# Retention transformer layer with SwiGLU and capacity-limited top-2 mixture of experts

A Trainium2 kernel in raw Bass, and a series of changes to it. Each change is traced through the code, then its result is given.

The kernel handles 4096 tokens in G = 8 groups of 512, and `steps` pipelines them so that step s runs attention for group s, the feed-forward part and routing for group s - 1, and the embedding and first norm for group s + 1. `hres` and `a` are double-buffered by group parity, while `hf`, `pl` and the PSUM banks are reused every step. Each engine runs its own instruction stream, and hand-overs are counting semaphores; inside `steps` nearly every awaited value is computed from the step number, a register expression inside `Fori`. `experts` then runs 32 experts, loading weights and slots two deep and adding the weighted results into `out` by accumulating scatter DMAs. The helper `wait` emits one `wait_ge`, or nothing for a constant of 0 or less, and `wait_apart` adds an increment of `passed` behind it when the value is a register.

## The inputs

The reference program's inputs, by name, type and shape:

~~~text
x: int32 [4, 1024]
L0_tok_emb_table: float32 [50257, 256]
L0_attn_norm1_w: float32 [256]
L0_attn_norm1_b: float32 [256]
L0_attn_wq: float32 [256, 256]
L0_attn_bq: float32 [256]
L0_attn_wk: float32 [256, 256]
L0_attn_bk: float32 [256]
L0_attn_wv: float32 [256, 256]
L0_attn_bv: float32 [256]
L0_attn_wg: float32 [256, 256]
L0_attn_bg: float32 [256]
L0_attn_wo: float32 [256, 256]
L0_attn_bo: float32 [256]
L0_attn_gn_w: float32 [256]
L0_attn_gn_b: float32 [256]
L0_attn_norm2_w: float32 [256]
L0_attn_norm2_b: float32 [256]
L0_attn_w_in: float32 [256, 1364]
L0_attn_b_in: float32 [1364]
L0_attn_w_out: float32 [682, 256]
L0_attn_b_out: float32 [256]
L0_ffn_gate_w: float32 [256, 32]
L0_ffn_gate_b: float32 [32]
L0_ffn_w1: float32 [32, 256, 1024]
L0_ffn_b1: float32 [32, 1024]
L0_ffn_w2: float32 [32, 1024, 256]
L0_ffn_b2: float32 [32, 256]
~~~

## The kernel

This version passes the check below. Parts that the changes do not touch are left out, as marked.

~~~python
import concourse.bass as bass
from concourse import mybir
from contextlib import ExitStack
import numpy as np
f32 = mybir.dt.float32
bf16 = mybir.dt.bfloat16
i32 = mybir.dt.int32
u32 = mybir.dt.uint32
ALU = mybir.AluOpType
ACT = mybir.ActivationFunctionType
AX = mybir.AxisListType
P = 128
B, S, D = 4, 1024, 256
T = B * S
KD = D // P
H, HD = 16, 16
J = 4
GT = J * P
G = T // GT
HID = 682
NH = -(-HID // P)
HW = [min(P, HID - n * P) for n in range(NH)]
E, F, C = 32, 1024, 308
MF = F // P
SP_ = 104
SJ = 3
CP = SP_ * SJ
ROW = D + 2
EPS = 1e-5
DUMP = CP
V_N1W, V_N1B, V_BQ, V_BK, V_BG, V_GNW, V_GNB, V_N2W, V_N2B = range(0, 18, 2)
V_BU = 18
V_BGL = V_BU + NH
V_ALL = V_BGL + NH
K_PE = 0
K_Q = K_PE + 8 * D
K_K = K_Q + KD * P
K_BD = K_K + KD * P
K_CAUSAL = K_BD + KD * P
K_ID = K_CAUSAL + P
K_STRICT = K_ID + P
K_IOTA = K_STRICT + P
K_TOK = K_IOTA + E
K_PAR = K_TOK + 8
K_ALL = K_PAR + 2
# ... lines 46 to 70 left out
def build(nc, idx, emb, consts, empty, vecs, rows, wq, wk, wv, wg, wo, w_in, w_out, gate_w, gate_b, w1, b1, w2, b2,
          out, xe):
    ctx = ExitStack()
    with ctx:
        def sb(name, shape, dt=f32):
            return ctx.enter_context(nc.sbuf_tensor(name, shape, dt))
        def sem(name):
            return ctx.enter_context(nc.semaphore(name))
# ... lines 79 to 140 left out
        def tiny(n):
            off[0] += n
            return small[:, off[0] - n:off[0]]
# ... lines 144 to 156 left out
        bank = [ctx.enter_context(nc.psum_tensor(f"bank{n}", [P, 512], f32)) for n in range(8)]
# ... lines 158 to 163 left out
        h_set, stats_h, ve_h_set, va_h_set, r1_set, r2_set, a_set, an_set, abo_set = (
            sem(n) for n in ("h_set", "stats_h", "ve_h_set", "va_h_set", "r1_set", "r2_set", "a_set", "an_set", "abo_set"))
        xT_full, xT_taken = sem("xT_full"), sem("xT_taken")
        qk_full, qk_taken = sem("qk_full"), sem("qk_taken")
# ... lines 168 to 180 left out
        u_full, u_taken, g_full, prod_set = sem("u_full"), sem("u_taken"), sem("g_full"), sem("prod_set")
        hx_add, hx_set = sem("hx_add"), sem("hx_set")
        o_full, hf_set, out_done = sem("o_full"), sem("hf_set"), sem("out_done")
        stats_3, ve_3_set, r_3_set, xt_set = (sem(n) for n in ("stats_3", "ve_3_set", "r_3_set", "xt_set"))
        xtT_full, xtT_taken = sem("xtT_full"), sem("xtT_taken")
        lg_full, lg_taken = sem("lg_full"), sem("lg_taken")
# ... lines 187 to 190 left out
        scattered = sem("scattered")
        bn = sem("bn")
        w1_in = [sem(f"w1_in{n}") for n in range(2)]
        w2_in = [sem(f"w2_in{n}") for n in range(2)]
# ... lines 195 to 197 left out
        y_full, y_taken = sem("y_full"), sem("y_taken")
        yt_full, yt_taken = sem("yt_full"), sem("yt_taken")
        added = sem("added")
        block = ctx.enter_context(nc.Block())
        def wait(eng, s, n):
            if isinstance(n, int) and n <= 0:
                return
            eng.wait_ge(s, n)
        def wait_apart(eng, s, n):
            wait(eng, s, n)
            if not isinstance(n, int):
                eng.sem_inc(passed, 1)
        def steps(eng, step):
            step(0, 0, True, False, True, 0)
            with eng.Fori(0, (G - 2) // 2) as i:
                for r in range(2):
                    step(i * 2 + (1 + r), (1 + r) % 2, True, True, True, i + r)
            step(G - 1, 1, True, True, False, G // 2 - 1)
            step(G, 0, False, True, False, G // 2)
        def experts(eng, part):
            part(0, 0, True, False, 1)
            part(1, 1, False, False, 1)
            with eng.Fori(0, (E - 4) // 2) as i:
                for r in range(2):
                    part(i * 2 + (2 + r), r, False, False, i + 2)
            part(E - 2, 0, False, False, E // 2)
            part(E - 1, 1, False, True, E // 2)
        @block.sync
        def _(sp):
            sp.dma_start(const[:, :], consts).then_inc(in_small, 16)
            sp.dma_start(vec[:, :], vecs).then_inc(in_small, 16)
            sp.dma_start(row[:, :, :], rows.partition_broadcast(P)).then_inc(in_small, 16)
            sp.dma_start(gb[:, :], gate_b.partition_broadcast(P)).then_inc(in_small, 16)
            sp.dma_start(Gw[:, :, :], gate_w.rearrange("(k p) n -> p k n", p=P)).then_inc(in_small, 16)
# ... lines 232 to 239 left out
            sp.dma_start(xe.rearrange("(e p j) n -> p e (j n)", e=E, p=SP_),
                         emptyrow[:, :].unsqueeze(1).to_broadcast([SP_, E, SJ * ROW])).then_inc(slots_empty, 16)
            sp.dma_start(B1[:, :, :], b1).then_inc(in_moe, 16)
            sp.dma_start(B2[:, :, :], b2).then_inc(in_moe, 16)
# ... lines 244 to 246 left out
            out_g = out[0:T, :].rearrange("(g j p) d -> g p j d", j=J, p=P)
            def step(s, par, first, second, ahead, seq):
                if second:
                    wait(sp, hf_set, 2 * s)
                    sp.dma_start(out_g[s - 1], hf[:, :, :]).then_inc(out_done, 16)
            steps(sp, step)
            sp.dma_start(out[T:T + DUMP, :].rearrange("(p j) d -> p (j d)", p=SP_), emptyrow[:, 0:SJ * D]).then_inc(out_done, 16)
            sp.wait_ge(scattered, 16 * 2 * J * G)
            xe_e = xe.rearrange("(e p j) n -> e p j n", e=E, p=SP_)
            def part(e, b, first, last, n):
                if first:
                    for x in range(2):
                        sp.dma_start(xr[x], xe_e[x]).then_inc(xr_in[x], 16)
                    return
                if last:
                    return
                wait(sp, y_full, 2 * e)
                sp.dma_start(W1[1 - b][:, :, :], w1[e + 1]).then_inc(w1_in[1 - b], 16)
                sp.dma_start(W2[1 - b][:, :, :], w2[e + 1]).then_inc(w2_in[1 - b], 16)
                wait(sp, added, 16 * SJ * e)
                sp.dma_start(xr[1 - b], xe_e[e + 1]).then_inc(xr_in[1 - b], 16)
            experts(sp, part)
            sp.wait_ge(out_done, 16 * (G + 1))
        @block.gpsimd
        def _(pool):
            pool.memset(half[:, :], -0.5).then_inc(consts_set, 1)
            pool.memset(euler[:, :], float(np.e)).then_inc(consts_set, 1)
            pool.memset(ones[:, :], 1.0).then_inc(consts_set, 1)
            pool.memset(oacc[:, :], 0.0).then_inc(consts_set, 1)
            pool.wait_ge(consts_set, 4)
            pool.wait_ge(in_small, 16 * 5)
            def gather(g):
                wait_apart(pool, h_set, g)
                pool.dma_start(idxg[:, :], idx[g]).then_inc(idx_in, 16)
                wait_apart(pool, idx_in, 16 * (g + 1))
                for j in range(J):
                    pool.indirect_dma_start(emb_in[:, j, :], None, emb,
                                            bass.IndirectOffsetOnAxis(ap=idxg[:, j:j + 1], axis=0)).then_inc(emb_landed, 16)
            def head(g, par):
                wait_apart(pool, emb_landed, 16 * J * (g + 1))
                pool.tensor_tensor(hres[par][:, :, :], emb_in[:, :, :], pe_tab[:, J * par:J * par + J, :],
                                   ALU.add).then_inc(h_set, 1)
            def head_roots(g, par):
                wait_apart(pool, stats_h, g + 1)
                pool.tensor_scalar(ve_h, mv_h[:, :, 1], EPS, None, ALU.add).then_inc(ve_h_set, 1)
                wait_apart(pool, ve_h_set, g + 1)
                pool.tensor_tensor(r1, ve_h, half[:, 0:J], ALU.pow).then_inc(r1_set, 1)
                wait_apart(pool, r1_set, g + 1)
                pool.tensor_tensor(va_h, r1, r1, ALU.mult).then_inc(va_h_set, 1)
                wait_apart(pool, va_h_set, 3 * g + 1)
                pool.tensor_tensor(va_h, va_h, mv_h[:, :, 1], ALU.mult).then_inc(va_h_set, 1)
                wait_apart(pool, va_h_set, 3 * g + 2)
                pool.tensor_scalar(va_h, va_h, EPS, None, ALU.add).then_inc(va_h_set, 1)
                wait_apart(pool, va_h_set, 3 * g + 3)
                pool.tensor_tensor(r2, va_h, half[:, 0:J], ALU.pow).then_inc(r2_set, 1)
            def a_plus_bo(g, par):
                wait_apart(pool, an_set, g + 1)
                pool.tensor_tensor(a[par][:, :, :], a[par][:, :, :],
                                   row[:, 1, :].unsqueeze(1).to_broadcast([P, J, D]), ALU.add).then_inc(abo_set, 1)
            gather(0)
            head(0, 0)
            head_roots(0, 0)
            a_plus_bo(0, 0)
            def step(s, par, first, second, ahead, seq):
                p = s - 1
                if ahead:
                    gather(s + 1)
                if second:
                    wait_apart(pool, wo_taken, 2 * s)
                    wait_apart(pool, out_done, 16 * p)
                    wait_apart(pool, xt_set, p)
                    pool.tensor_tensor(hf[:, :, :], hres[1 - par][:, :, :], a[1 - par][:, :, :], ALU.add).then_inc(hx_add, 1)
                    wait_apart(pool, hx_add, s)
                    pool.tensor_tensor(hf[:, :, :], hf[:, :, :], row[:, 2, :].unsqueeze(1).to_broadcast([P, J, D]),
                                       ALU.add).then_inc(hx_set, 1)
                if ahead:
                    head(s + 1, 1 - par)
                    head_roots(s + 1, 1 - par)
                if first:
                    for n in range(2):
                        if n == 1 and ahead:
                            a_plus_bo(s + 1, 1 - par)
                        wait_apart(pool, gvar_set, 2 * s + n + 1)
                        gv = gvar[:, 32 * n:32 * n + 32]
                        pool.tensor_scalar(gv, gv, 1.0 / HD, EPS, ALU.mult, ALU.add).then_inc(gve_set, 1)
                        wait_apart(pool, gve_set, 2 * s + n + 1)
                        pool.tensor_tensor(grst[:, 32 * n:32 * n + 32], gv, half[:, 0:32], ALU.pow).then_inc(grst_set, 1)
                if second:
                    wait_apart(pool, stats_3, s)
                    pool.tensor_scalar(ve_3, mv_3[:, :, 1], EPS, None, ALU.add).then_inc(ve_3_set, 1)
                    wait_apart(pool, ve_3_set, s)
                    pool.tensor_tensor(r_3, ve_3, half[:, 0:J], ALU.pow).then_inc(r_3_set, 1)
                    wait_apart(pool, dl_set, s)
                    pool.tensor_tensor(ed, euler[:, :], dl, ALU.pow).then_inc(ed_set, 1)
                if first:
                    wait_apart(pool, stats_2, s + 1)
                    pool.tensor_scalar(ve_2, mv_2[:, :, 1], EPS, None, ALU.add).then_inc(ve_2_set, 1)
                    wait_apart(pool, ve_2_set, s + 1)
                    pool.tensor_tensor(r_2, ve_2, half[:, 0:J], ALU.pow).then_inc(r_2_set, 1)
                if second:
                    if isinstance(s, int) and s == 1:
                        pass
                    pool.wait_ge(slots_empty, 16)
                    wait_apart(pool, slot_set, s)
                    wait_apart(pool, wt_set, s)
                    for j in range(J):
                        for k in range(2):
                            pool.indirect_dma_start(
                                xe, bass.IndirectOffsetOnAxis(ap=slot[:, 2 * j + k:2 * j + k + 1], axis=0),
                                pl[:, j, k, :], None, bounds_check=E * CP - 1, oob_is_err=False).then_inc(scattered, 16)
            steps(pool, step)
            def part(e, b, first, last, n):
                if first:
                    pool.wait_ge(out_done, 16 * (G + 1))
                wait_apart(pool, added, 16 * SJ * e)
                for j in range(SJ):
                    if j == 0:
                        wait_apart(pool, yt_taken, 2 * (e + 1))
                    pool.indirect_dma_start(
                        out, bass.IndirectOffsetOnAxis(ap=xr[b][:, j, D:D + 1].bitcast(i32), axis=0),
                        yw[:, j, :], None, compute_op=ALU.add).then_inc(added, 16)
            experts(pool, part)
            pool.wait_ge(added, 16 * SJ * E)
        @block.scalar
        def _(act):
            act.wait_ge(in_small, 16 * 5)
            def vcol(n):
                return vec[:, n:n + 1]
            def normed(g, par):
                wait(act, a_set, g + 1)
                wait(act, r2_set, g + 1)
                for j in range(J):
                    last = act.activation(an[:, j, :], a[par][:, j, :], ACT.Copy, scale=r2[:, j:j + 1])
                last.then_inc(an_set, 1)
            def xT(g):
                for k in range(KD):
                    wait(act, xT_full, KD * g + k + 1)
                    act.activation(xnT[:, k, :], bank[6 + k][:, :], ACT.Identity,
                                   scale=vcol(V_N1W + k), bias=vcol(V_N1B + k)).then_inc(xT_taken, 1)
            normed(0, 0)
            xT(0)
            def step(s, par, first, second, ahead, seq):
                p = s - 1
                def u(j):
                    if not second:
                        return
                    wait(act, u_full, NH * p + j + 1)
                    wait(act, prod_set, NH * p + max(j - 1, 0))
                    w = HW[j]
                    act.activation(su[0:w, j % 2, :], bank[4][0:w, :], ACT.Silu,
                                   bias=vec[0:w, V_BU + j:V_BU + j + 1]).then_inc(u_taken, 1)
                def take_ret(c):
                    if not first:
                        return
                    wait(act, ret_full, J * s + c + 1)
                    if c == 0:
                        wait(act, gn_set, 2 * s)
                    act.activation(ret[:, c, :], bank[6][:, 0:D], ACT.Copy).then_inc(ret_taken, 1)
                def squares(n):
                    if not first:
                        return
                    wait(act, xc_set, 2 * s + n + 1)
                    wait(act, gvar_set, 2 * s + n)
                    act.activation(sq[:, :, :], ret[:, 2 * n:2 * n + 2, :], ACT.Square).then_inc(sq_set, 1)
                if second:
                    for k in range(KD):
                        wait(act, x2T_full, KD * p + k + 1)
# ... lines 414 to 437 left out
                take_ret(3)
                if ahead:
                    normed(s + 1, 1 - par)
                u(5)
                squares(1)
                if first:
                    for m in range(KD):
                        wait(act, gnT_full, KD * s + m + 1)
                        act.activation(gnT[:, m, :], bank[m][:, :], ACT.Identity,
                                       scale=vcol(V_GNW + m), bias=vcol(V_GNB + m)).then_inc(gnT_taken, 1)
                if second:
                    for k in range(KD):
                        wait(act, xtT_full, KD * p + k + 1)
                        act.activation(xtT[:, k, :], bank[4 + k][:, :], ACT.Copy).then_inc(xtT_taken, 1)
                if ahead:
                    xT(s + 1)
            steps(act, step)
            act.wait_ge(in_moe, 32)
            def part(e, b, first, last, n):
                def take_x(e, b):
                    for k in range(KD):
                        wait(act, xeT_full, KD * e + k + 1)
                        act.activation(xeT[b][:, k, :], bank[4 + k][:, 0:CP], ACT.Copy).then_inc(xeT_taken, 1)
                if first:
                    take_x(0, 0)
                for m in range(MF):
                    wait(act, h1_full, MF * e + m + 1)
                    if m == 0:
                        wait(act, y_full, KD * e)
                    act.activation(heT[:, m, :], bank[m % 2][:, 0:CP], ACT.Gelu,
                                   bias=B1_e(act, e, m)).then_inc(h1_taken, 1)
                if not last:
                    take_x(e + 1, 1 - b)
            def B1_e(act, e, m):
                return B1[:, :, :].rearrange("p e m -> p (e m)")[:, bass.ds(e * MF + m, 1)]
            experts(act, part)
        @block.vector
        def _(dve):
            dve.wait_ge(in_small, 16 * 5)
            dve.tensor_copy(strict[:, :], const[:, K_STRICT:K_IOTA]).then_inc(strict_set, 1)
            dve.tensor_copy(tokf[:, :], tok0).then_inc(strict_set, 1)
            dve.wait_ge(consts_set, 4)
            def stats(x, st, mv, done, n_bn):
                for j in range(J):
                    last = dve.bn_stats(st[:, j, :], x[:, j, :])
                last.then_inc(bn, 1)
                wait_apart(dve, bn, n_bn)
                for j in range(J):
                    last = dve.bn_aggr(mv[:, j, :], st[:, j, :])
                last.then_inc(done, 1)
            def bn_count(s, first, second, ahead, which):
                n = 1 + (3 * s - 1 if not (isinstance(s, int) and s == 0) else 0)
                if isinstance(s, int) and s == G:
                    n = 1 + 3 * s - 2
                order = [ahead, second, first]
                return n + sum(order[:which + 1])
            def head_stats(g, par, n_bn):
                wait(dve, h_set, g + 1)
                stats(hres[par], st_h, mv_h, stats_h, n_bn)
            def head_norm(g, par):
                wait(dve, r1_set, g + 1)
                wait(dve, hx_add, g - 1)
                for j in range(J):
                    last = dve.tensor_scalar(a[par][:, j, :], hres[par][:, j, :], mv_h[:, j, 0:1], r1[:, j:j + 1],
                                             ALU.subtract, ALU.mult)
                last.then_inc(a_set, 1)
            head_stats(0, 0, 1)
            head_norm(0, 0)
            def step(s, par, first, second, ahead, seq):
                p = s - 1
                def glu(j):
                    if not second:
                        return
                    w = HW[j]
                    wait(dve, g_full, NH * p + j + 1)
                    wait(dve, u_taken, NH * p + j + 1)
                    dve.scalar_tensor_tensor(prodT[0:w, j, :], bank[5][0:w, :], vec[0:w, V_BGL + j:V_BGL + j + 1],
                                             su[0:w, j % 2, :], ALU.add, ALU.mult).then_inc(prod_set, 1)
                def mask(c):
                    if not first:
                        return
                    for q in range(4):
                        wait(dve, sc_full, 16 * s + 4 * c + q + 1)
                        dve.tensor_tensor(sm[:, q, :, :], bank[q][:, :].rearrange("p (h n) -> p h n", h=4),
                                          causal.unsqueeze(1).to_broadcast([P, 4, P]), ALU.mult).then_inc(sc_masked, 1)
                def next_state(c):
                    if not first:
                        return
                    wait(dve, kv_full, J * s + c + 1)
                    if par == 0 and c == 0:
                        dve.tensor_tensor(state[:, :], bank[7][:, 0:D], bd_tab, ALU.mult).then_inc(state_set, 1)
                        return
                    dve.tensor_tensor(stmp[:, :], bank[7][:, 0:D], state[:, :], ALU.add).then_inc(kv_added, 1)
                    dve.wait_ge(kv_added, seq * 7 + (4 * par + c))
                    dve.tensor_tensor(state[:, :], stmp[:, :], bd_tab, ALU.mult).then_inc(state_set, 1)
                def gn_mean(n):
                    if not first:
                        return
                    r4 = ret[:, 2 * n:2 * n + 2, :].rearrange("p j (h d) -> p (j h) d", h=H)
                    gs = gsum[:, 32 * n:32 * n + 32]
                    wait(dve, ret_taken, J * s + 2 * n + 2)
                    dve.tensor_reduce(gs, r4, AX.X, ALU.add).then_inc(gsum_set, 1)
                    wait(dve, gsum_set, 2 * s + n + 1)
                    dve.scalar_tensor_tensor(r4, gs.unsqueeze(2).to_broadcast([P, 32, HD]), -1.0 / HD, r4,
                                             ALU.mult, ALU.add).then_inc(xc_set, 1)
                def gn_var(n):
                    if not first:
                        return
                    wait(dve, sq_set, 2 * s + n + 1)
                    if n == 0:
                        wait(dve, grst_set, 2 * s)
                    dve.tensor_reduce(gvar[:, 32 * n:32 * n + 32],
                                      sq[:, :, :].rearrange("p j (h d) -> p (j h) d", h=H), AX.X, ALU.add).then_inc(gvar_set, 1)
                if first:
                    for n in range(4):
                        w, m = n // 2, n % 2
                        wait(dve, qk_full, 4 * s + n + 1)
                        dve.scalar_tensor_tensor(
                            (qT, kT)[w][:, m, :].rearrange("p (j n) -> p j n", j=J),
                            bank[n][:, :].rearrange("p (j n) -> p j n", j=J),
                            vec[:, (V_BQ, V_BK)[w] + m:(V_BQ, V_BK)[w] + m + 1],
                            (q_tab, k_tab)[w][:, m, :].unsqueeze(1).to_broadcast([P, J, P]),
                            ALU.add, ALU.mult).then_inc(qk_taken, 1)
                    for i in range(2):
                        wait(dve, v_full, 2 * s + i + 1)
                        dve.tensor_tensor(v[:, 2 * i:2 * i + 2, :], bank[i][:, :].rearrange("p (j d) -> p j d", j=2),
                                          row[:, 0, :].unsqueeze(1).to_broadcast([P, 2, D]), ALU.add).then_inc(v_taken, 1)
                glu(0)
                mask(0)
                glu(1)
                if ahead:
                    head_stats(s + 1, 1 - par, bn_count(s, first, second, ahead, 0))
                next_state(0)
                mask(1)
                glu(2)
                next_state(1)
                mask(2)
                glu(3)
                gn_mean(0)
                next_state(2)
                mask(3)
                glu(4)
                gn_var(0)
                next_state(3)
                if ahead:
                    head_norm(s + 1, 1 - par)
                glu(5)
                gn_mean(1)
                gn_var(1)
                if second:
                    wait(dve, hx_set, s)
                    for i in range(2):
                        wait(dve, o_full, 2 * p + i + 1)
                        dve.tensor_tensor(hf[:, 2 * i:2 * i + 2, :], bank[4 + i][:, :].rearrange("p (j d) -> p j d", j=2),
                                          hf[:, 2 * i:2 * i + 2, :], ALU.add).then_inc(hf_set, 1)
                    dve.wait_ge(hf_set, 2 * s)
                    stats(hf, st_3, mv_3, stats_3, bn_count(s, first, second, ahead, 1))
                if first:
                    for n in range(2):
                        wait(dve, grst_set, 2 * s + n + 1)
                        dve.tensor_tensor(gn[:, 2 * n:2 * n + 2, :].rearrange("p j (h d) -> p (j h) d", h=H),
                                          ret[:, 2 * n:2 * n + 2, :].rearrange("p j (h d) -> p (j h) d", h=H),
                                          grst[:, 32 * n:32 * n + 32].unsqueeze(2).to_broadcast([P, 32, HD]),
                                          ALU.mult).then_inc(gn_set, 1)
                if second:
                    wait(dve, r_3_set, s)
                    wait(dve, scattered, 16 * 2 * J * p)
                    for j in range(J):
                        last = dve.tensor_scalar(pl[:, j, :, 0:D], hf[:, j, :].unsqueeze(1).to_broadcast([P, 2, D]),
                                                 mv_3[:, j, 0:1], r_3[:, j:j + 1], ALU.subtract, ALU.mult)
                    last.then_inc(xt_set, 1)
                if first:
                    for m in range(KD):
                        wait(dve, gnT_taken, KD * s + m + 1)
                        dve.tensor_tensor(gnT[:, m, :], gnT[:, m, :], gateT[:, m, :], ALU.mult).then_inc(gg_set, 1)
                def residual(i):
                    if not first:
                        return
                    wait(dve, abo_set, s + 1)
                    wait(dve, wo_full, 2 * s + i + 1)
                    dve.tensor_tensor(a[par][:, 2 * i:2 * i + 2, :], bank[2 + i][:, :].rearrange("p (j d) -> p j d", j=2),
                                      a[par][:, 2 * i:2 * i + 2, :], ALU.add).then_inc(wo_taken, 1)
                residual(0)
                if second:
                    wait(dve, lg_full, s)
                    dve.tensor_tensor(lgs[:, :, :], bank[4][:, 0:J * E].rearrange("p (j e) -> p j e", j=J),
                                      gb[:, :].unsqueeze(1).to_broadcast([P, J, E]), ALU.add).then_inc(lg_taken, 1)
                    wait_apart(dve, lg_taken, s)
                    for j in range(J):
                        last = dve.max(m8[:, j, :], lgs[:, j, :])
                    last.then_inc(top_set, 1)
                    wait(dve, top_set, 2 * p + 1)
                    dve.tensor_tensor(dl, m8[:, :, 1], m8[:, :, 0], ALU.subtract).then_inc(dl_set, 1)
# ... lines 631 to 635 left out
                    dve.wait_ge(route, 7 * p + 1)
                    dve.tensor_tensor(oh[:, :, :], iota.unsqueeze(1).to_broadcast([P, J * 2, E]),
                                      idf[:, :, :].rearrange("p j k -> p (j k)").unsqueeze(2).to_broadcast([P, J * 2, E]),
                                      ALU.is_equal).then_inc(oh_set, 1)
                    wait(dve, oh_set, s)
                    o4 = oh[:, :, :].rearrange("p (j k) e -> p j k e", k=2)
                    dve.tensor_tensor(osum[:, :, :], o4[:, :, 0, :], o4[:, :, 1, :], ALU.add).then_inc(osum_set, 1)
                residual(1)
                if first:
                    wait(dve, wo_taken, 2 * s + 2)
                    stats(a[par], st_2, mv_2, stats_2, bn_count(s, first, second, ahead, 2))
                if second:
                    wait(dve, ed_set, s)
                    dve.tensor_scalar(den, ed, 1.0, None, ALU.add).then_inc(route, 1)
                    dve.wait_ge(route, 7 * p + 2)
                    dve.reciprocal(wt1, den).then_inc(route, 1)
# ... lines 652 to 655 left out
                    wait(dve, wt_set, s)
                    dve.tensor_scalar(tokf[:, :], tokf[:, :], float(GT), None, ALU.add)
                    wait(dve, cnt_full, s)
                    dve.tensor_tensor(ohc[:, :, :].rearrange("p (j k) e -> p j k e", k=2),
                                      bank[5][:, 0:J * E].rearrange("p (j e) -> p j e", j=J).unsqueeze(2).to_broadcast([P, J, 2, E]),
                                      oh[:, :, :].rearrange("p (j k) e -> p j k e", k=2), ALU.mult).then_inc(cnt_taken, 1)
                    dve.tensor_reduce(osg[:, :], osum[:, :, :].rearrange("p j e -> p e j"), AX.X, ALU.add).then_inc(route, 1)
                    dve.wait_ge(cnt_taken, s)
                    dve.tensor_reduce(pos, ohc[:, :, :], AX.X, ALU.add).then_inc(route, 1)
                    dve.wait_ge(route, 7 * p + 5)
                    dve.tensor_tensor(oacc[:, :], oacc[:, :], osg[:, :], ALU.add).then_inc(oacc_set, 1)
                    dve.scalar_tensor_tensor(slf, idf[:, :, :].rearrange("p j k -> p (j k)"), float(CP), pos,
                                             ALU.mult, ALU.add).then_inc(route, 1)
                    dve.tensor_scalar(over, pos, float(C), 1e6, ALU.is_ge, ALU.mult).then_inc(route, 1)
                    dve.wait_ge(route, 7 * p + 7)
                    dve.tensor_tensor(slot[:, :], slf, over, ALU.add).then_inc(slot_set, 1)
                if first:
                    wait(dve, r_2_set, s + 1)
                    for j in range(J):
                        last = dve.tensor_scalar(x2n[:, j, :], a[par][:, j, :], mv_2[:, j, 0:1], r_2[:, j:j + 1],
                                                 ALU.subtract, ALU.mult)
                    last.then_inc(x2n_set, 1)
            steps(dve, step)
            def part(e, b, first, last, n):
                def weighted(e, b):
                    wait(dve, added, 16 * SJ * e)
                    for n in range(2):
                        wait(dve, yt_full, 2 * e + n + 1)
                        for j in ((0, 1), (2,))[n]:
                            ins = dve.tensor_scalar(yw[:, j, :], bank[2 + n][0:SP_, (j % 2) * D:(j % 2 + 1) * D],
                                                    xr[b][:, j, D + 1:D + 2], None, ALU.mult)
                        ins.then_inc(yt_taken, 1)
                if not first:
                    weighted(e - 1, 1 - b)
                for k in range(KD):
                    wait(dve, y_full, KD * e + k + 1)
                    dve.tensor_scalar(yT[:, k, :], bank[6 + k][:, 0:CP],
                                      B2[:, :, :].rearrange("p e k -> p (e k)")[:, bass.ds(e * KD + k, 1)], None,
                                      ALU.add).then_inc(y_taken, 1)
                if last:
                    weighted(e, b)
# ... lines 697 to 699 left out
        def _(pe):
            pe.wait_ge(in_small, 16 * 5)
            pe.wait_ge(strict_set, 2)
            pe.wait_ge(consts_set, 4)
            def mm(o, l, r, start, stop, loose=False):
                return pe.matmul(o, l, r, start=start, stop=stop, skip_group_check=loose)
            def xT(g):
                wait(pe, an_set, g + 1)
                wait(pe, ret_taken, J * g)
                wait(pe, state_set, J * g)
                for k in range(KD):
                    for j in range(J):
                        last = pe.transpose(bank[6 + k][:, j * P:(j + 1) * P], an[:, j, k * P:(k + 1) * P], ident)
                    last.then_inc(xT_full, 1)
            xT(0)
            pe.wait_ge(in_w, 16 * 5)
            def step(s, par, first, second, ahead, seq):
                p = s - 1
                def glu(j):
                    if not second:
                        return
                    w = HW[j]
                    if j == 0:
                        wait(pe, x2T_taken, KD * s)
                        if first:
                            wait(pe, gate_taken, KD * (s + 1))
                        else:
                            wait(pe, lg_taken, p)
                            wait(pe, cnt_taken, p)
                    wait(pe, u_taken, NH * p + j)
                    for k in range(KD):
                        last = mm(bank[4][0:w, :], Win[:, k, j * P:j * P + w], x2T[:, k, :], k == 0, k == KD - 1)
                    last.then_inc(u_full, 1)
                    wait(pe, prod_set, NH * p + j)
                    for k in range(KD):
                        last = mm(bank[5][0:w, :], Win[:, k, HID + j * P:HID + j * P + w], x2T[:, k, :], k == 0, k == KD - 1)
                    last.then_inc(g_full, 1)
# ... lines 737 to 847 left out
                if second:
                    wait(pe, xt_set, s)
                    wait(pe, hf_set, 2 * s)
                    for k in range(KD):
                        for j in range(J):
# ... lines 853 to 856 left out
                def out_proj(i):
                    if not first:
                        return
                    wait(pe, gg_set, KD * (s + 1))
                    for jj in range(2):
                        j = 2 * i + jj
                        for m in range(KD):
                            last = mm(bank[2 + i][:, jj * D:(jj + 1) * D], gnT[:, m, j * P:(j + 1) * P], Wo[:, m, :],
                                      m == 0, m == KD - 1)
                    last.then_inc(wo_full, 1)
# ... lines 867 to 884 left out
            def chunk(c):
                chunk(c).then_inc(ret_full, 1)
            steps(pe, step)
            def part(e, b, first, last, n):
                def to_features(e, b, n):
                    wait(pe, xr_in[b], 16 * n)
                    wait(pe, xeT_taken, KD * e)
                    for k in range(KD):
                        for j in range(SJ):
                            ins = pe.transpose(bank[4 + k][:, j * SP_:(j + 1) * SP_], xr[b][:, j, k * P:(k + 1) * P],
                                               const[0:SP_, K_ID:K_ID + SP_])
                        ins.then_inc(xeT_full, 1)
                def to_tokens(e):
                    wait(pe, y_taken, KD * (e + 1))
                    wait(pe, yt_taken, 2 * e)
                    for n in range(2):
                        for j in ((0, 1), (2,))[n]:
                            for k in range(KD):
                                ins = pe.transpose(bank[2 + n][0:SP_, (j % 2) * D + k * P:(j % 2) * D + (k + 1) * P],
                                                   yT[:, k, j * SP_:(j + 1) * SP_], ident)
                        ins.then_inc(yt_full, 1)
                if first:
                    to_features(0, 0, 1)
                wait(pe, w1_in[b], 16 * n)
                wait(pe, xeT_taken, KD * (e + 1))
                for m in range(MF):
                    wait(pe, h1_taken, MF * e + m - 1)
                    for k in range(KD):
                        ins = mm(bank[m % 2][:, 0:CP], W1[b][:, k, m * P:(m + 1) * P], xeT[b][:, k, :], k == 0, k == KD - 1)
                    ins.then_inc(h1_full, 1)
                if not first:
                    to_tokens(e - 1)
                if not last:
                    to_features(e + 1, 1 - b, n if b == 0 else n + 1)
                wait(pe, w2_in[b], 16 * n)
                wait(pe, h1_taken, MF * (e + 1))
                for k in range(KD):
                    wait(pe, y_taken, KD * e)
                    for m in range(MF):
                        ins = mm(bank[6 + k][:, 0:CP], W2[b][:, m, k * P:(k + 1) * P], heT[:, m, :], m == 0, m == MF - 1)
                    ins.then_inc(y_full, 1)
                if last:
                    to_tokens(e)
            experts(pe, part)
def kernel(**x):
    import concourse.bacc as _bacc
    from concourse.bass_utils import run_bass_kernel_spmd as _run
    def get(name):
        return np.asarray(x[name])
    def columns(a, n):
        a = np.concatenate([a, np.zeros(n * P - a.shape[0], a.dtype)])
        return a.reshape(n, P).T
    A, M = "L0_attn_", "L0_ffn_"
# ... lines 938 to 956 left out
    args = [nc.dram_tensor(n, v.shape, mybir.dt.from_np(v.dtype), kind="ExternalInput").ap() for n, v in arrays.items()]
    out = nc.dram_tensor("out", [T + DUMP, D], f32, kind="ExternalOutput").ap()
    xe = nc.dram_tensor("xe", [E * CP, ROW], f32, kind="Internal").ap()
# ... lines 960 to 963 left out
~~~

## The check

Each version is built for the chip and then run in the instruction-level simulator with its race detector on. The run must end, and the outputs must be finite and agree with the reference within bounds. A version can fail by a data race (a PSUM bank conflict among them), a semaphore race, a deadlock, NaN or inf, wrong values, a read of memory that it has not written, or a refusal by the build. The simulator fills memory that was never written with NaN and refuses most reads of bytes that still belong to an earlier tile.

## Change 1, to the kernel above

~~~diff
--- before.py
+++ after.py
@@ -313,13 +313,13 @@
                     gather(s + 1)
                 if second:
                     wait_apart(pool, wo_taken, 2 * s)
-                    wait_apart(pool, out_done, 16 * p)
-                    wait_apart(pool, xt_set, p)
-                    pool.tensor_tensor(hf[:, :, :], hres[1 - par][:, :, :], a[1 - par][:, :, :], ALU.add).then_inc(hx_add, 1)
+                    hp = hres[1 - par][:, :, :]
+                    pool.tensor_tensor(hp, hp, a[1 - par][:, :, :], ALU.add).then_inc(hx_add, 1)
                     wait_apart(pool, hx_add, s)
-                    pool.tensor_tensor(hf[:, :, :], hf[:, :, :], row[:, 2, :].unsqueeze(1).to_broadcast([P, J, D]),
-                                       ALU.add).then_inc(hx_set, 1)
+                    pool.tensor_tensor(hp, hp, row[:, 2, :].unsqueeze(1).to_broadcast([P, J, D]), ALU.add).then_inc(hx_set, 1)
                 if ahead:
+                    if second:
+                        wait_apart(pool, hf_set, 2 * s)
                     head(s + 1, 1 - par)
                     head_roots(s + 1, 1 - par)
                 if first:
@@ -565,8 +565,6 @@
                 glu(0)
                 mask(0)
                 glu(1)
-                if ahead:
-                    head_stats(s + 1, 1 - par, bn_count(s, first, second, ahead, 0))
                 next_state(0)
                 mask(1)
                 glu(2)
@@ -579,19 +577,20 @@
                 glu(4)
                 gn_var(0)
                 next_state(3)
-                if ahead:
-                    head_norm(s + 1, 1 - par)
                 glu(5)
                 gn_mean(1)
                 gn_var(1)
                 if second:
                     wait(dve, hx_set, s)
+                    wait(dve, out_done, 16 * p)
                     for i in range(2):
                         wait(dve, o_full, 2 * p + i + 1)
                         dve.tensor_tensor(hf[:, 2 * i:2 * i + 2, :], bank[4 + i][:, :].rearrange("p (j d) -> p j d", j=2),
-                                          hf[:, 2 * i:2 * i + 2, :], ALU.add).then_inc(hf_set, 1)
+                                          hres[1 - par][:, 2 * i:2 * i + 2, :], ALU.add).then_inc(hf_set, 1)
                     dve.wait_ge(hf_set, 2 * s)
-                    stats(hf, st_3, mv_3, stats_3, bn_count(s, first, second, ahead, 1))
+                    stats(hf, st_3, mv_3, stats_3, bn_count(s, first, second, False, 1))
+                if ahead:
+                    head_stats(s + 1, 1 - par, bn_count(s, first, second, True, 1))
                 if first:
                     for n in range(2):
                         wait(dve, grst_set, 2 * s + n + 1)
@@ -606,6 +605,8 @@
                         last = dve.tensor_scalar(pl[:, j, :, 0:D], hf[:, j, :].unsqueeze(1).to_broadcast([P, 2, D]),
                                                  mv_3[:, j, 0:1], r_3[:, j:j + 1], ALU.subtract, ALU.mult)
                     last.then_inc(xt_set, 1)
+                if ahead:
+                    head_norm(s + 1, 1 - par)
                 if first:
                     for m in range(KD):
                         wait(dve, gnT_taken, KD * s + m + 1)
~~~

The change forms the residual sum in place in `hres[1 - par]`, leaves `hf` written by the vector engine only, and moves `head_stats` and `head_norm` later in its step. Two things are to be checked: whether the `u_taken` and `sq_set` counts awaited before `head_norm` can arrive without that call's `a_set`, and whether `head` overwrites `hres[1 - par]` only after its sum has been read.

In `step` the vector engine now issues `glu(5)`, `gn_mean(1)` and `gn_var(1)` before `head_norm(s + 1, 1 - par)`. The scalar engine's order is `take_ret(3)`, `normed(s + 1, 1 - par)`, `u(5)`, `squares(1)`. In step 0 `second` is false, so `glu(5)` returns. `gn_var(1)` waits for `sq_set` 2, and the second increment comes from `squares(1)`. Before that, `normed(1, 1)` waits for `a_set` 2. `head_norm(0, 0)` raised it to 1; the next rise is in `head_norm(1, 1)`, behind `gn_var(1)` on the vector queue. Vector waits for scalar, scalar waits for vector, and neither count arrives.

`head` waits for `hf_set` at 2 * s, and each step's two `tensor_tensor` calls that read `hres[1 - par]` raise it once each. Both halves are read before the overwrite, so this place holds.

A second circle exists: the `gn` loop awaits `grst_set` 2 * s + 2, which follows `a_plus_bo(s + 1, 1 - par)` and therefore `an_set`, `normed` and the same `a_set`. `gn_var(1)` stands earlier, so step 0 deadlocks there.

Verdict: it deadlocks.

Result: the version deadlocked.

~~~text
DeadlockException: Deadlock detected!
simulate(): machine quiescent with 29 timeline(s) still parked — deadlock:
  core 0 I-1405: parked on SemWait { wait: SyncWait { sync_type: semaphore, id: 140, ant_name: Some("sq_set"), wait_mode: sem_ge_imm, wait_value: Some(2), wait_reg: None }, receive_overhead_ns: 7 }
  core 0 I-1407: parked on DeviceAcquire { device: Engine { engine: DVE, component: WAIT_STAGE }, role: OTHER, parts: DeviceParts { mask: 65535, mode: 0 } }
  core 0 I-1408: parked on DeviceAcquire { device: Engine { engine: DVE, component: WAIT_STAGE }, role: OTHER, parts: DeviceParts { mask: 65535, mode: 0 } }
  core 0 I-1409: parked on DeviceAcquire { device: Engine { engine: DVE, component: WAIT_STAGE }, role: OTHER, parts: DeviceParts { mask: 65535, mode: 0 } }
[cut]
~~~

## Change 2, to the kernel above

~~~diff
--- before.py
+++ after.py
@@ -276,31 +276,31 @@
             pool.wait_ge(consts_set, 4)
             pool.wait_ge(in_small, 16 * 5)
             def gather(g):
-                wait_apart(pool, h_set, g)
+                wait(pool, h_set, g)
                 pool.dma_start(idxg[:, :], idx[g]).then_inc(idx_in, 16)
-                wait_apart(pool, idx_in, 16 * (g + 1))
+                wait(pool, idx_in, 16 * (g + 1))
                 for j in range(J):
                     pool.indirect_dma_start(emb_in[:, j, :], None, emb,
                                             bass.IndirectOffsetOnAxis(ap=idxg[:, j:j + 1], axis=0)).then_inc(emb_landed, 16)
             def head(g, par):
-                wait_apart(pool, emb_landed, 16 * J * (g + 1))
+                wait(pool, emb_landed, 16 * J * (g + 1))
                 pool.tensor_tensor(hres[par][:, :, :], emb_in[:, :, :], pe_tab[:, J * par:J * par + J, :],
                                    ALU.add).then_inc(h_set, 1)
             def head_roots(g, par):
-                wait_apart(pool, stats_h, g + 1)
+                wait(pool, stats_h, g + 1)
                 pool.tensor_scalar(ve_h, mv_h[:, :, 1], EPS, None, ALU.add).then_inc(ve_h_set, 1)
-                wait_apart(pool, ve_h_set, g + 1)
+                wait(pool, ve_h_set, g + 1)
                 pool.tensor_tensor(r1, ve_h, half[:, 0:J], ALU.pow).then_inc(r1_set, 1)
-                wait_apart(pool, r1_set, g + 1)
+                wait(pool, r1_set, g + 1)
                 pool.tensor_tensor(va_h, r1, r1, ALU.mult).then_inc(va_h_set, 1)
-                wait_apart(pool, va_h_set, 3 * g + 1)
+                wait(pool, va_h_set, 3 * g + 1)
                 pool.tensor_tensor(va_h, va_h, mv_h[:, :, 1], ALU.mult).then_inc(va_h_set, 1)
-                wait_apart(pool, va_h_set, 3 * g + 2)
+                wait(pool, va_h_set, 3 * g + 2)
                 pool.tensor_scalar(va_h, va_h, EPS, None, ALU.add).then_inc(va_h_set, 1)
-                wait_apart(pool, va_h_set, 3 * g + 3)
+                wait(pool, va_h_set, 3 * g + 3)
                 pool.tensor_tensor(r2, va_h, half[:, 0:J], ALU.pow).then_inc(r2_set, 1)
             def a_plus_bo(g, par):
-                wait_apart(pool, an_set, g + 1)
+                wait(pool, an_set, g + 1)
                 pool.tensor_tensor(a[par][:, :, :], a[par][:, :, :],
                                    row[:, 1, :].unsqueeze(1).to_broadcast([P, J, D]), ALU.add).then_inc(abo_set, 1)
             gather(0)
~~~

The change replaces `wait_apart` by `wait` in `gather`, `head`, `head_roots` and `a_plus_bo`, so register-valued waits there are no longer followed by an increment of `passed`. Two things are to be checked: whether each of these waits, without that increment, still builds and holds back the instruction after it, and whether the chain through `ve_h`, `r1` and `va_h` stays ordered across loop iterations.

`wait_apart` itself begins with `wait(eng, s, n)`, so the gpsimd engine already receives `eng.wait_ge(s, n)` with these register values; the diff keeps that call, semaphore and count. Plain register waits also stand in front of a DMA in `wait(sp, hf_set, 2 * s)` and of compute in `dve.wait_ge(hf_set, 2 * s)`. Each changed wait directly precedes the instruction it guards, in program order. No printed line awaits `passed`. Each of these waits therefore builds and holds.

Per group `ve_h_set` and `r1_set` rise once and `va_h_set` three times. Group g asks for g + 1, g + 1, then 3g + 1, 3g + 2, 3g + 3; the next group starts at 3g + 4. Every link waits for the write just issued.

Across iterations, `r1` is last read by `head_norm(g)`, ahead of `head_stats(g + 1)` on the vector queue, strict FIFO by the Trainium skill's "PSUM — Partial Sum Buffer". `head_roots(g + 1)` awaits that `stats_h`. `a_plus_bo(g)` awaits `an_set` g + 1, which `normed(g)` raises after `r2_set` g + 1, so `va_h` and `r2` are free too.

Verdict: it passes the check.

Result: the version passed the check.

## Change 3, to the kernel above

~~~diff
--- before.py
+++ after.py
@@ -313,13 +313,13 @@
                     gather(s + 1)
                 if second:
                     wait_apart(pool, wo_taken, 2 * s)
-                    wait_apart(pool, out_done, 16 * p)
-                    wait_apart(pool, xt_set, p)
-                    pool.tensor_tensor(hf[:, :, :], hres[1 - par][:, :, :], a[1 - par][:, :, :], ALU.add).then_inc(hx_add, 1)
+                    hp = hres[1 - par][:, :, :]
+                    pool.tensor_tensor(hp, hp, a[1 - par][:, :, :], ALU.add).then_inc(hx_add, 1)
                     wait_apart(pool, hx_add, s)
-                    pool.tensor_tensor(hf[:, :, :], hf[:, :, :], row[:, 2, :].unsqueeze(1).to_broadcast([P, J, D]),
-                                       ALU.add).then_inc(hx_set, 1)
+                    pool.tensor_tensor(hp, hp, row[:, 2, :].unsqueeze(1).to_broadcast([P, J, D]), ALU.add).then_inc(hx_set, 1)
                 if ahead:
+                    if second:
+                        wait_apart(pool, hf_set, 2 * s)
                     head(s + 1, 1 - par)
                     head_roots(s + 1, 1 - par)
                 if first:
@@ -565,8 +565,6 @@
                 glu(0)
                 mask(0)
                 glu(1)
-                if ahead:
-                    head_stats(s + 1, 1 - par, bn_count(s, first, second, ahead, 0))
                 next_state(0)
                 mask(1)
                 glu(2)
@@ -586,12 +584,15 @@
                 gn_var(1)
                 if second:
                     wait(dve, hx_set, s)
+                    wait(dve, out_done, 16 * p)
                     for i in range(2):
                         wait(dve, o_full, 2 * p + i + 1)
                         dve.tensor_tensor(hf[:, 2 * i:2 * i + 2, :], bank[4 + i][:, :].rearrange("p (j d) -> p j d", j=2),
-                                          hf[:, 2 * i:2 * i + 2, :], ALU.add).then_inc(hf_set, 1)
+                                          hres[1 - par][:, 2 * i:2 * i + 2, :], ALU.add).then_inc(hf_set, 1)
                     dve.wait_ge(hf_set, 2 * s)
-                    stats(hf, st_3, mv_3, stats_3, bn_count(s, first, second, ahead, 1))
+                    stats(hf, st_3, mv_3, stats_3, bn_count(s, first, second, False, 1))
+                if ahead:
+                    head_stats(s + 1, 1 - par, bn_count(s, first, second, True, 1))
                 if first:
                     for n in range(2):
                         wait(dve, grst_set, 2 * s + n + 1)
@@ -606,6 +607,8 @@
                         last = dve.tensor_scalar(pl[:, j, :, 0:D], hf[:, j, :].unsqueeze(1).to_broadcast([P, 2, D]),
                                                  mv_3[:, j, 0:1], r_3[:, j:j + 1], ALU.subtract, ALU.mult)
                     last.then_inc(xt_set, 1)
+                if ahead:
+                    head_norm(s + 1, 1 - par)
                 if first:
                     for m in range(KD):
                         wait(dve, gnT_taken, KD * s + m + 1)
~~~

The change forms the residual sum in place in `hres[1 - par]`, moves `head_stats` after `stats(hf, ...)`, and adds a `head_norm` call after `xt_set`. Two things are to be checked: whether every `head_norm` call follows the `head_stats` that leads to the `r1_set` it awaits, and whether `a_set` rises once per group, as `normed` counts it.

After `next_state(3)` the vector engine still calls `head_norm(s + 1, 1 - par)`, and the diff adds a second call after `xt_set`. `head_stats(s + 1, ...)` now stands between them, behind `gn_var(1)`. In step 0 the first call waits for `r1_set` 2. `head_roots(0, 0)` raised it to 1; the second rise is in `head_roots(1, 1)` on gpsimd, which first waits for `stats_h` 2. That increment comes from the `bn_aggr` of `head_stats(1, ...)`, behind the waiting `head_norm` on the vector queue. Vector waits for `r1_set`, gpsimd waits for `stats_h`, and each holds the increment the other needs.

`a_set` starts at 1 from `head_norm(0, 0)`, and two calls per step would make it 3 after step 0. `normed(1, 1)` asks for 2 and `normed(2, 0)` for 3, so the `a_set` wait of `normed(2, 0)` would be met before group 2 is normalised, and the repeated call would rewrite `a[1 - par]` after its first release. This second fault is not reached, because step 0 never passes its first `head_norm`. The kernel deadlocks there.

Verdict: it deadlocks.

Result: the version deadlocked.

~~~text
DeadlockException: Deadlock detected!
simulate(): machine quiescent with 29 timeline(s) still parked — deadlock:
  core 0 I-1401: parked on SemWait { wait: SyncWait { sync_type: semaphore, id: 115, ant_name: Some("r1_set"), wait_mode: sem_ge_imm, wait_value: Some(2), wait_reg: None }, receive_overhead_ns: 7 }
  core 0 I-1402: parked on DeviceAcquire { device: Engine { engine: DVE, component: WAIT_STAGE }, role: OTHER, parts: DeviceParts { mask: 65535, mode: 0 } }
  core 0 I-1403: parked on DeviceAcquire { device: Engine { engine: DVE, component: WAIT_STAGE }, role: OTHER, parts: DeviceParts { mask: 65535, mode: 0 } }
  core 0 I-1404: parked on DeviceAcquire { device: Engine { engine: DVE, component: WAIT_STAGE }, role: OTHER, parts: DeviceParts { mask: 65535, mode: 0 } }
[cut]
~~~

## Change 4, to the kernel above

~~~diff
--- before.py
+++ after.py
@@ -358,10 +358,10 @@
             def part(e, b, first, last, n):
                 if first:
                     pool.wait_ge(out_done, 16 * (G + 1))
-                wait_apart(pool, added, 16 * SJ * e)
+                wait(pool, added, 16 * SJ * e)
                 for j in range(SJ):
                     if j == 0:
-                        wait_apart(pool, yt_taken, 2 * (e + 1))
+                        wait(pool, yt_taken, 2 * (e + 1))
                     pool.indirect_dma_start(
                         out, bass.IndirectOffsetOnAxis(ap=xr[b][:, j, D:D + 1].bitcast(i32), axis=0),
                         yw[:, j, :], None, compute_op=ALU.add).then_inc(added, 16)
@@ -481,7 +481,7 @@
                 for j in range(J):
                     last = dve.bn_stats(st[:, j, :], x[:, j, :])
                 last.then_inc(bn, 1)
-                wait_apart(dve, bn, n_bn)
+                wait(dve, bn, n_bn)
                 for j in range(J):
                     last = dve.bn_aggr(mv[:, j, :], st[:, j, :])
                 last.then_inc(done, 1)
~~~

The change replaces `wait_apart` by `wait` for `added` and `yt_taken` in the gpsimd `part` and for `bn` in `stats`, dropping the increments of `passed`. Two things are to be checked: whether the register-valued wait on `bn` still builds and holds back `bn_aggr`, and whether the adjacent waits on `added` and `yt_taken` both hold before the first accumulating `indirect_dma_start`.

`stats` issues four `bn_stats`, the last raising `bn`, then waits for `n_bn` before `bn_aggr`. `wait` still calls `wait_ge`, and the passing code already has the register-valued `dve.wait_ge(hf_set, 2 * s)` on this engine. `head_stats(0, 0, 1)` makes `bn` 1 and step 0 makes it 3. In loop step s the count starts at 3 * s, and the three calls ask for 3s + 1, 3s + 2, 3s + 3; step 7 asks for 22 and 23, step 8 for 24. Each value names the `bn_stats` just issued. The Trainium skill's "VectorE: DVE Perf Modes" says that the drain does not make a same-engine read after write safe and names a semaphore as one cure; that semaphore remains.

On gpsimd, `added` at 48 * e and `yt_taken` at 2 * (e + 1) both precede the DMA of j = 0 in program order. The skill's "DMA: Bandwidth & Descriptors" says the issuing sequencer waits before dispatch, so both hold. The passing code already places two register waits side by side, as in `wait(pe, xt_set, s)` and `wait(pe, hf_set, 2 * s)`. `weighted(e, b)` raises `yt_taken` twice, after `yw` rows 0 and 1 and after row 2, having itself awaited `added` 48 * e. `yw` is complete and earlier accumulations have landed.

Verdict: it passes the check.

Result: the version passed the check.

## Change 5, to the kernel above

~~~diff
--- before.py
+++ after.py
@@ -313,13 +313,13 @@
                     gather(s + 1)
                 if second:
                     wait_apart(pool, wo_taken, 2 * s)
-                    wait_apart(pool, out_done, 16 * p)
-                    wait_apart(pool, xt_set, p)
-                    pool.tensor_tensor(hf[:, :, :], hres[1 - par][:, :, :], a[1 - par][:, :, :], ALU.add).then_inc(hx_add, 1)
+                    hp = hres[1 - par][:, :, :]
+                    pool.tensor_tensor(hp, hp, a[1 - par][:, :, :], ALU.add).then_inc(hx_add, 1)
                     wait_apart(pool, hx_add, s)
-                    pool.tensor_tensor(hf[:, :, :], hf[:, :, :], row[:, 2, :].unsqueeze(1).to_broadcast([P, J, D]),
-                                       ALU.add).then_inc(hx_set, 1)
+                    pool.tensor_tensor(hp, hp, row[:, 2, :].unsqueeze(1).to_broadcast([P, J, D]), ALU.add).then_inc(hx_set, 1)
                 if ahead:
+                    if second:
+                        wait_apart(pool, hf_set, 2 * s)
                     head(s + 1, 1 - par)
                     head_roots(s + 1, 1 - par)
                 if first:
@@ -586,10 +586,11 @@
                 gn_var(1)
                 if second:
                     wait(dve, hx_set, s)
+                    wait(dve, out_done, 16 * p)
                     for i in range(2):
                         wait(dve, o_full, 2 * p + i + 1)
                         dve.tensor_tensor(hf[:, 2 * i:2 * i + 2, :], bank[4 + i][:, :].rearrange("p (j d) -> p j d", j=2),
-                                          hf[:, 2 * i:2 * i + 2, :], ALU.add).then_inc(hf_set, 1)
+                                          hres[1 - par][:, 2 * i:2 * i + 2, :], ALU.add).then_inc(hf_set, 1)
                     dve.wait_ge(hf_set, 2 * s)
                     stats(hf, st_3, mv_3, stats_3, bn_count(s, first, second, ahead, 1))
                 if first:
~~~

The change forms the residual sum in place in `hres[1 - par]`, makes `head` wait for `hf_set`, and has the vector engine write `hf` from `hres` after `out_done`. Two things are to be checked: whether every read of the previous group's `hf` ends before `hf` is rewritten, and whether the `h_set` awaited in `head_stats` can arrive without an `hf_set` the vector engine issues later.

Each output DMA of `hf` adds 16 to `out_done`, so `wait(dve, out_done, 16 * p)` covers the p groups sent before step s. The vector engine's own readers, `stats(hf, ...)` and the `tensor_scalar` into `pl`, stand in the preceding step, and that step's vector waits cover them: `bn` for the first, and for the second `lg_full`, which the tensor engine raises after its own wait for `xt_set`. In step 1, p is 0 and no earlier `hf` exists to protect, so this place cannot stop that step.

`head_stats(s + 1, 1 - par, ...)` stays after `glu(1)`, well before the two `tensor_tensor` calls that raise `hf_set`. On gpsimd, `head(s + 1, 1 - par)` now sits behind `wait_apart(pool, hf_set, 2 * s)` whenever `second` is true. Step 0 skips that wait, so `head(0, 0)` and `head(1, 1)` bring `h_set` to 2.

In step 1 the vector engine reaches `head_stats(2, 0, ...)` and waits for `h_set` 3. That increment belongs to `head(2, 0)`, where gpsimd waits for `hf_set` 2. Both increments of `hf_set` come from vector instructions queued behind the waiting `head_stats`. Vector waits for gpsimd and gpsimd for vector, so the first loop trip deadlocks.

Verdict: it deadlocks.

Result: the version deadlocked.

~~~text
DeadlockException: Deadlock detected!
simulate(): machine quiescent with 26 timeline(s) still parked — deadlock:
  Core 0: DVE waits for PL, PL waits for DVE.
  The program has branches, so an instruction said to be still to come may never run.
  Core 0: DVE is stuck at I-1520 (BNStats, kernel.py:482): h_set (Sem111) is 2 and must be >= 3. PL I-302 (TensorTensor, ker
~~~
